# A change to a kernel

A Trainium2 kernel in raw Bass. Each change is traced through the code before it is run; then its result is given, and at the end why.

## The inputs

The reference program's inputs, by name, type and shape:

~~~text
x: float32 [3125, 128]
src: int32 [103125]
dst: int32 [103125]
edge_attr_16: float32 [103125, 16]
edge_weight: float32 [103125]
L0_gnn_W1: float32 [128, 128]
L0_gnn_b1: float32 [128]
L0_gnn_W2: float32 [128, 128]
L0_gnn_b2: float32 [128]
L0_gnn_eps: float32 []
L1_gnn_W1: float32 [128, 128]
L1_gnn_b1: float32 [128]
L1_gnn_W2: float32 [128, 128]
L1_gnn_b2: float32 [128]
L2_gnn_W1: float32 [128, 128]
L2_gnn_att_src1: float32 [8, 16]
L2_gnn_att_dst1: float32 [8, 16]
L2_gnn_b1: float32 [128]
L2_gnn_W2: float32 [128, 128]
L2_gnn_att_src2: float32 [1, 128]
L2_gnn_att_dst2: float32 [1, 128]
L2_gnn_b2: float32 [128]
L3_gnn_Ws: float32 [5, 128, 128]
L3_gnn_bs: float32 [5, 128]
L3_gnn_ews: float32 [5, 128, 16]
L3_gnn_ebs: float32 [5, 128]
~~~

## The kernel

This version passes the check below. Parts that the changes do not touch are left out, as marked.

~~~python
from contextlib import ExitStack, contextmanager
import concourse.bass as bass
from concourse import mybir
F32 = mybir.dt.float32
BF16 = mybir.dt.bfloat16
I16 = mybir.dt.int16
I32 = mybir.dt.int32
ALU = mybir.AluOpType
ACT = mybir.ActivationFunctionType
AX_X = mybir.AxisListType.X
P = 128
N_NODES = 3125
N_EDGES = 103125
D = 128
FE = 16
TILES = -(-N_NODES // P)
NP = TILES * P
STRIP = 5
STRIPS = TILES // STRIP
CS = 3
SW = STRIP * P
BANK = 512
# ... lines 23 to 27 left out
PAIR = 2
RE = 1024
RP = 102
ROWS = RP * RE // ROW
ROW_TILES = -(-ROWS // P)
WD = 2
TW = P // WD
WINDOWS = TILES * TW
LIVE_WINDOWS = -(-N_NODES // WD)
KEYS = WD * TILES
BW = 8
QW = 4
QUADS = 5
HOTS = 3
EC = 36
# ... lines 43 to 48 stand in the diff
CW = CB * CBANKS
HEADS = 8
HC = D // HEADS
LAYERS = 5
# ... lines 53 to 60 left out
LIVE = N_NODES + 1
RISE = 2.0 ** 40
CHUNKS = ((0, 6), (6, 12), (12, 18), (18, TILES))
V_PARTS = tuple((lo, lo + PERIOD) for lo in range(0, TILES, PERIOD))
assert CW >= N_NODES and TILES % STRIP == 0 and RP * RE >= N_EDGES + SLOTS * ROW
assert E_SLAB - EC * P >= N_EDGES and E_SLAB > RP * RE
class Memory:
# ... lines 68 to 70 left out
    def sb(self, name, shape, dtype):
        return self.ctx.enter_context(self.nc.sbuf_tensor(f"{self.phase}_{name}", shape, dtype))
    def ps(self, name, shape, dtype=F32):
        return self.ctx.enter_context(self.nc.psum_tensor(f"{self.phase}_{name}", shape, dtype))
    def sem(self, name):
        self.sems.append(self.nc.alloc_semaphore(f"{self.phase}_{name}"))
        return self.sems[-1]
# ... lines 78 to 82 left out
class Chain:
    def __init__(self, eng, sem, before=0):
        self.eng, self.sem, self.n, self.before = eng, sem, 0, before
    def __call__(self, ins):
        self.n += 1
        ins.then_inc(self.sem, 1)
        self.eng.wait_ge(self.sem, self.before + self.n)
# ... lines 90 to 103 left out
def halves(w):
    return [(0, BANK), (BANK, w)]
def edge_records(nc, a, k):
    with ExitStack() as ctx:
        m = Memory(nc, ctx, "rec")
        src, dst, after = (m.sb(n, [RP, RE], I32) for n in ("src", "dst", "after"))
        w, rest = m.sb("w", [RP, RE], F32), m.sb("rest", [RP, RE], F32)
# ... lines 111 to 116 left out
        one = m.sb("one", [1, 1], F32)
# ... lines 118 to 122 left out
        row = m.sb("row", [1, WINDOWS], F32)
# ... lines 124 to 126 left out
        pS = m.ps("pS", [TW, TILES])
        loaded, lasts, iotas, eps_in, stored = (m.sem(n) for n in ("loaded", "lasts", "iotas", "eps_in", "stored"))
        parts, weights, masks, tile_counted, flagged, turned, chain, row_out, scaled, gaps_done = (
            m.sem(n) for n in ("parts", "weights", "masks", "tile_counted", "flagged", "turned", "chain", "row_out",
                               "scaled", "gaps_done"))
# ... lines 132 to 134 left out
            def _(sp):
                sp.dma_start(last_i[:, :], a["row_last"]).then_inc(lasts, 16)
                for t, v in ((src, a["src"][0:RP * RE]), (dst, a["dst"][0:RP * RE]), (w, a["w"][0:RP * RE]),
                             (after, a["dst"][1:RP * RE + 1])):
                    sp.dma_start(t[:, :], v.rearrange("(p e) -> p e", e=RE)).then_inc(loaded, 16)
                sp.dma_start(eps[:, :], a["eps"].partition_broadcast(P)).then_inc(eps_in, 16)
                sp.wait_ge(parts, 2)
                sp.wait_ge(weights, 4)
                sp.dma_start(k.records.rearrange("(p r) f -> p r f", p=RP),
                             rec[:, :, :].rearrange("p (r e) f -> p r (e f)", e=ROW)).then_inc(stored, 16)
                sp.wait_ge(stored, 16)
# ... lines 146 to 162 left out
            def _(act):
                act.wait_ge(loaded, 64)
                nc.scalar.activation(rec[:, :, 3], w[:, :], ACT.Copy).then_inc(weights, 1)
                act.wait_ge(weights, 2)
                nc.scalar.activation(rec[:, :, 4], rest[:, :], ACT.Copy).then_inc(weights, 1)
                act.wait_ge(tile_counted, ROW_TILES)
                nc.scalar.activation(row[:, :].rearrange("p (b n) -> p b n", b=4), pC[:, :, 0:quarter],
                                     ACT.Copy).then_inc(row_out, 1)
# ... lines 171 to 272 left out
    shape = [P, n // PAIR, KEYS, PAIR]
# ... lines 274 to 279 left out
        ins = dve.tensor_tensor(key_hot[:, :, 1 + f], key_hot[:, :, 0], weight.broadcast_to(shape), ALU.mult)
# ... lines 281 to 285 left out
        ins = pe.matmul(out[:, KEYS:2 * KEYS], low_hot, key_hot[:, f, :], start=False, stop=f == PARTS,
                        skip_group_check=True)
# ... lines 288 to 302 left out
        slab_in, stored = ([m.sem(f"{n}{s}") for s in (0, 1)] for n in ("slab_in", "stored"))
        x_in, keyed, turned, tabs, hot0, hots, quads = (
            m.sem(n) for n in ("x_in", "keyed", "turned", "tabs", "hot0", "hots", "quads"))
# ... lines 306 to 324 left out
        def part_of(n, part):
            return (pw[:, n % QUADS, 0:QW * 2 * KEYS].rearrange("p (w f j) -> p w f j", w=QW, f=2)[:, :, part]
                    .rearrange("p w (t a) -> p a w t", t=WD))
        with nc.Block() as block:
            @block.sync
            def _(sp):
                sp.dma_start(k.x[:, :, :], a["x"].rearrange("(t p) f -> p t f", p=P)).then_inc(x_in, 16)
                for t in range(TILES):
                    sp.wait_ge(v_ready, t + 1)
                    sp.dma_start(k.vT[:, t * P:(t + 1) * P], v[:, t % 2, :]).then_inc(stored[t % 2], 16)
                for s in (0, 1):
                    sp.wait_ge(stored[s], 16 * len(range(s, TILES, 2)))
            @block.gpsimd
            def _(pool):
                for t in range(TILES):
                    if t > 1:
                        pool.wait_ge(turned, t - 1)
                    for j in range(SLOTS):
                        pool.indirect_dma_start(slab[:, t % 2, j * ROW:(j + 1) * ROW, :].rearrange("p e f -> p (e f)"),
                                                None, k.records,
                                                bass.IndirectOffsetOnAxis(ap=k.rows[:, t, j:j + 1], axis=0)
                                                ).then_inc(slab_in[t % 2], 16)
# ... lines 347 to 448 left out
        prev, v = m.sb("prev", [P, BW * WD], F32), m.sb("v", [P, BW * WD], F32)
# ... lines 450 to 452 left out
        moved, idx_ready, slab_in, gathered, keyed, turned, tabs, hot0, hots = (
            m.sem(n) for n in ("moved", "idx_ready", "slab_in", "gathered", "keyed", "turned", "tabs", "hot0", "hots"))
        taken, multiplied, weighted, summed, contracted, prev_in, v_ready, stored = (
            m.sem(n) for n in ("taken", "multiplied", "weighted", "summed", "contracted", "prev_in", "v_ready",
                               "stored"))
# ... lines 458 to 475 left out
        def part_of(part):
            return pw[:, :, part * KEYS:(part + 1) * KEYS].rearrange("p w (t a) -> p a w t", t=WD)
# ... lines 478 to 493 left out
                loops(sp, "sp", nothing, nothing, batch, nothing)
# ... lines 495 to 542 left out
            def _(act):
                def tile(p, t, i, n):
                    act.wait_ge(turned, i + 2)
                    act.wait_ge(hots, n + 1)
                    nc.scalar.activation(tab[:, :, :], pT[:, :, :], ACT.Copy).then_inc(tabs, 1)
                def batch(t, b, i, n):
                    act.wait_ge(multiplied, n + 2)
                    act.wait_ge(contracted, n + 1)
                    nc.scalar.activation(wt[:, :, :, :], part_of(1), ACT.Copy).then_inc(weighted, 1)
                loops(act, "act", nothing, tile, batch, nothing)
# ... lines 553 to 579 left out
def flat(ap):
    return ap.rearrange("p t f -> p (t f)")
# ... lines 582 to 597 left out
        y, sq, out, rest = (m.sb(n, [P, STRIP, D], F32) for n in ("y", "sq", "out", "rest"))
# ... lines 599 to 605 left out
        chain, normed, stored, split = (m.sem(n) for n in ("chain", "normed", "stored", "split"))
# ... lines 607 to 632 left out
            def _(pool):
                for i in range(STRIPS):
                    pool.wait_ge(normed, i + 1)
                    split_strip(pool, split, out, rest, parts, i)
# ... lines 637 to 691 left out
def split_strip(pool, done, x, rest, parts, i):
    link = Chain(pool, done, i * SPLIT_STEPS)
    at = slice(i * STRIP, (i + 1) * STRIP)
    link(pool.tensor_copy(parts[:, 0, at, :], x[:, :, :]))
    link(pool.tensor_tensor(rest[:, :, :], x[:, :, :], parts[:, 0, at, :], ALU.subtract))
    link(pool.tensor_copy(parts[:, 1, at, :], rest[:, :, :]))
    link(pool.tensor_tensor(parts[:, 2, at, :], rest[:, :, :], parts[:, 1, at, :], ALU.subtract))
    assert link.n == SPLIT_STEPS
def aggregate_strip(pe, pA, k, parts, i, features_ready=None, edge_terms=None):
# ... lines 701 to 712 stand in the diff
                                    .rearrange("p a n -> p (a n)"),
                                    start=False, stop=False, skip_group_check=True)
    if edge_terms:
        edge_terms()
    return pe.matmul(pA[:, 0:1], k.zeros[:, 0:P], k.zeros[:, 0:1], start=False, stop=True,
                     skip_group_check=True)
def mean_layer(nc, a, k, parts):
    with ExitStack() as ctx:
        m = Memory(nc, ctx, "mean")
        wT = m.sb("wT", [P, 2, D], F32)
        b1, b2 = m.sb("b1", [P, 1], F32), m.sb("b2", [P, D], F32)
# ... lines 724 to 731 stand in the diff
        places = m.sb("places", [P, P, EG], BF16)
        feat, left = m.sb("feat", [P, 2, EB, FE], F32), m.sb("left", [P, 2, EB, FE], F32)
# ... lines 734 to 743 stand in the diff
        turned, cs_ready, cs_used, agg_out, deg_out = (
            m.sem(n) for n in ("turned", "cs_ready", "cs_used", "agg_out", "deg_out"))
# ... lines 746 to 752 stand in the diff
        half = SW // 2
        FIRST, HIDDEN, SECOND, ROOT = 2, 4, 6, 10
        FINISH, LOAD, STORE = 6, 12, 20
        HB = EC // EB
# ... lines 757 to 759 left out
        def part_of(n, part):
            return eparts[:, n % 2, :, 1 + FE * part:1 + FE * (part + 1)]
        with nc.Block() as block:
            @block.sync
            def _(sp):
                def edges(t):
                    return sp.value_load(k.bases[0:1, t:t + 1], min_val=0, max_val=E_SLAB - EC * P)
                def load_dst(t):
                    if t > 1:
                        sp.wait_ge(hots, (t - 1) * HB)
                    sp.dma_start(dst[:, t % 2, :], a["dst"][bass.ds(edges(t), EC * P)]
                                 .rearrange("(p c) -> p c", c=EC)).then_inc(dst_in[t % 2], 16)
                def load_batch(n):
# ... lines 773 to 776 left out
                        sp.wait_ge(lower, n - 1)
# ... lines 778 to 786 stand in the diff
                for j in (0, 1):
                    sp.dma_start(w[:, j, :], a[f"w{j + 1}_1"]).then_inc(consts, 16)
                with nc.allow_non_contiguous_dma(reason="one value per partition"):
# ... lines 790 to 793 left out
                sp.dma_start(x[:, :, :], strip_of(k.x1, 0)).then_inc(loaded, 16)
# ... lines 795 to 811 stand in the diff
                    link = Chain(dve, deg_out, i * 2)
# ... lines 813 to 819 left out
                    dve.tensor_tensor(aggT[:, :], aggT[:, :], rdeg[:, :], ALU.mult).then_inc(aggT_ready, 1)
# ... lines 821 to 837 left out
                def match(n):
                    t, b = divmod(n, HB)
                    if b == 0:
                        dve.wait_ge(dst_in[t % 2], 16 * (t // 2 + 1))
                        dve.tensor_scalar(key[:, t % 2, 0:EC], dst[:, t % 2, :], float(t * P), None,
                                          ALU.subtract).then_inc(keyed, 1)
                        dve.wait_ge(keyed, t + 1)
                    if n > 1:
                        dve.wait_ge(chunks, n - 1)
                    shape = [P, (EB + 1) // EG, P, EG]
                    of = key[:, t % 2, b * EB:(b + 1) * EB + 1].rearrange("p (g c) -> p g c", c=EG)
                    dve.tensor_tensor(hot[:, n % 2], places[:, :, :].unsqueeze(1).broadcast_to(shape),
# ... lines 850 to 860 stand in the diff
                dve.wait_ge(made, 3)
                match(0)
                dve.wait_ge(w_turned, 1)
                dve.tensor_copy(wT[:, :, :], flatB[:, 0:2 * D].rearrange("p (j f) -> p j f", j=2)).then_inc(w_ready, 1)
# ... lines 865 to 934 left out
            def _(pe):
# ... lines 936 to 947 left out
                def add(n):
# ... lines 949 to 954 left out
                    for part in (0, 1, 2, None):
                        for h in (0, 1):
                            stat = ones[:, :] if part is None else parts[:, part, t, :]
                            ins = pe.matmul((pD if part is None else pA)[:, h, 0:half], stat,
                                            cs[:, n % CS, h * half:(h + 1) * half],
                                            start=t == 0 and part in (0, None), stop=t == TILES - 1 and part in (2, None),
                                            skip_group_check=True)
                    ins.then_inc(cs_used, 1)
                def batch(n):
                    t, b = divmod(n, HB)
                    pe.wait_ge(hots, n + 1)
                    pe.wait_ge(low, n + 1)
# ... lines 967 to 973 stand in the diff
                def first(i):
# ... lines 975 to 1002 left out
def rest_of_sums(nc, a, k):
    with ExitStack() as ctx:
        m = Memory(nc, ctx, "rsum")
        feat, left = m.sb("feat", [P, EB, FE], F32), m.sb("left", [P, EB, FE], F32)
        dst, key = m.sb("dst", [P, EB], I32), m.sb("key", [P, EB], F32)
        tile_at = m.sb("tile_at", [P, TILES], F32)
# ... lines 1009 to 1021 stand in the diff
            with eng.Fori(0, eng.value_load(k.passes[0:1, 8:9], min_val=1, max_val=ROWS // 128 + 2)) as p:
                before(p)
                with eng.Fori(0, eng.value_load(k.passes[0:1, 10:11], min_val=1, max_val=TILES)) as t:
                    with eng.Fori(0, eng.value_load(k.passes[0:1, 11:12], min_val=1, max_val=EC // EB)) as b:
                        body(t, b, eng.snap(done))
                        eng.reg_add(done, done, 1)
        def nothing(p):
            pass
# ... lines 1030 to 1056 stand in the diff
                          allow_small_or_imprecise_dtypes=True)
                pool.iota(iota[:, :], [[1, P]], base=0, channel_multiplier=0,
# ... lines 1059 to 1073 stand in the diff
                    for step, (to, ins) in enumerate((
                            (f[0], (feat, None)), (left[:, :, :], (feat, f[0])),
                            (f[1], (left, None)), (f[2], (left, f[1])))):
                        if step:
                            dve.wait_ge(part, n * (STEPS - 1) + (step + 1))
                            dve.nop(nofuse=True)
                        if ins[1] is None:
                            dve.tensor_copy(to, ins[0][:, :, :]).then_inc(part, 1)
                        else:
                            dve.tensor_tensor(to, ins[0][:, :, :], ins[1], ALU.subtract).then_inc(part, 1)
                    dve.wait_ge(keyed, n + 1)
                    dve.nop(nofuse=True)
                    for c in range(EB):
                        ins = dve.tensor_scalar(hot[:, c, :], iota[:, :], key[:, c:c + 1], None, ALU.is_equal)
# ... lines 1088 to 1097 stand in the diff
                    pe.wait_ge(hots, n + 1)
# ... lines 1099 to 1112 stand in the diff
        m = Memory(nc, ctx, f"lin{g.n}")
        w = m.sb("w", [P, D], F32)
# ... lines 1115 to 1120 left out
        consts, ones_set, turned, xT_ready, xh, tab_ready, terms, chain = (
            m.sem(n) for n in ("consts", "ones_set", "turned", "xT_ready", "xh", "tab_ready", "terms", "chain"))
        loaded, stored = ([m.sem(f"{n}{s}") for s in (0, 1)] for n in ("loaded", "stored"))
# ... lines 1124 to 1205 left out
        rows = m.sb("rows", [TILES, len(shares), heads, P], F32)
        pT = m.ps("pT", [TILES, len(shares), 2 * BANK])
        turned, ready, stored = m.sem("turned"), m.sem("ready"), m.sem("stored")
        with nc.Block() as block:
            @block.tensor
            def _(pe):
                with on_path(pe, k, path):
                    for i, (j, _) in enumerate(shares):
                        by_head = g.att[:, j, :].rearrange("p (t h) -> p h t", h=heads)
                        for h in range(heads):
                            ins = pe.transpose(pT[:, i, h * P:(h + 1) * P], by_head[:, h, :], k.ident[:, :])
                    ins.then_inc(turned, 1)
            @block.scalar
            def _(act):
                with on_path(act, k, path):
                    act.wait_ge(turned, 1)
                    for i in range(len(shares)):
                        nc.scalar.activation(rows[:, i, :, :].rearrange("t h p -> t (h p)"),
                                             pT[:, i, 0:heads * P], ACT.Copy).then_inc(ready, 1)
            @block.sync
            def _(sp):
                with on_path(sp, k, path):
                    for i, (_, dram) in enumerate(shares):
                        sp.wait_ge(ready, i + 1)
                        sp.dma_start(dram.rearrange("h (t p) -> t h p", p=P), rows[:, i, :, :]).then_inc(stored, 16)
                    sp.wait_ge(stored, 16 * len(shares))
# ... lines 1232 to 1235 left out
        row = m.sb("row", [P, NP], F32)
# ... lines 1237 to 1239 left out
        one = m.sb("one", [P, 1], F32)
        bias_set, loaded, far_ready, far_used, kept = (
            m.sem(n) for n in ("bias_set", "loaded", "far_ready", "far_used", "kept"))
        with nc.Block() as block:
            @block.sync
            def _(sp):
                with on_path(sp, k, True):
                    with sp.Fori(0, heads) as h:
                        sp.wait_ge(far_used, h * TILES + 1)
                        sp.dma_start(row[:, :], g.src_rows[bass.ds(h, 1), :].rearrange("a n -> (a n)")
                                     .partition_broadcast(P)).then_inc(loaded, 16)
# ... lines 1251 to 1315 left out
        chain, ends_ready, turned, end_ready, spread = (
            m.sem(n) for n in ("chain", "ends_ready", "turned", "end_ready", "spread"))
# ... lines 1318 to 1335 left out
            def _(pe):
                pe.wait_ge(ends_ready, 1)
                for j in (0, 1):
                    ins = pe.transpose(pT[:, j, :], ends[:, j:j + 1], k.ident[:, :])
                ins.then_inc(turned, 1)
                pe.wait_ge(end_ready, 1)
                pe.matmul(pB[:, :], ones[:, :], end[:, 0:1], start=True, stop=True).then_inc(spread, 1)
# ... lines 1343 to 1346 left out
        identb = m.sb("identb", [P, P], BF16)
        made, turned, upper, lower = m.sem("made"), m.sem("turned"), m.sem("upper"), m.sem("lower")
# ... lines 1349 to 1433 left out
        sums = m.sb("sums", [P, STRIP, w1], F32)
        acc = m.ps("acc", [P, 2, 2 * BANK])
        tab_in, stored = m.sem("tab_in"), m.sem("stored")
        shares_in = [[m.sem(f"shares_in{s}{x}") for x in (0, 1)] for s in (0, 1)]
        exps, larger, weights, steps_done, acc_ready, acc_out = (
            m.sem(n) for n in ("exps", "larger", "weights", "steps_done", "acc_ready", "acc_out"))
# ... lines 1440 to 1548 left out
        row = m.sb("row", [P, NP], F32)
        e = m.sb("e", [P, SLOTS, SW], F32)
        near, far = m.sb("near", [P, TILES], F32), m.sb("far", [P, TILES], F32)
        sums = m.sb("sums", [P, 2, STRIP, w1], F32)
        acc = m.ps("acc", [P, 2, 2 * BANK])
        tab_in, row_in = ([m.sem(f"{n}{i}") for i in range(STRIPS)] for n in ("tab_in", "row_in"))
        stored = [m.sem(f"stored{x}") for x in (0, 1)]
        near_ready, far_ready, exps, weights, steps_done, acc_out = (
            m.sem(n) for n in ("near_ready", "far_ready", "exps", "weights", "steps_done", "acc_out"))
# ... lines 1558 to 1590 left out
            def _(act):
                nc.scalar.activation(near[:, :], g.att[:, 0, :], ACT.Exp, bias=k.top[:, 2:3]).then_inc(near_ready, 1)
                act.wait_ge(far_ready, 1)
                for j in range(STRIPS):
                    act.wait_ge(row_in[j], 16)
                    def step(n, s, slot):
                        act.wait_ge(steps_done, n + 1)
                        act.nop(nofuse=True)
                        nc.scalar.activation(e[:, slot, :], row[:, j * SW:(j + 1) * SW], ACT.Exp,
                                             bias=far[:, bass.ds(s, 1)]).then_inc(exps, 1)
                    each_step(act, step, j)
# ... lines 1602 to 1648 left out
    PER_BANK = BANK // (2 * half)
    groups = range(TILES // PER_BANK)
# ... lines 1651 to 1655 left out
        row = m.sb("row", [P, LIVE], F32)
        mask = m.sb("mask", [P, MASKS, LIVE], BF16)
        v = m.sb("v", [P, TILES, 3, 3, w1], BF16)
        rest = m.sb("rest", [P, V_PARTS[0][1], 2, w1], F32)
# ... lines 1660 to 1662 left out
        row_in, tab_in, stored = [m.sem(f"row_in{x}") for x in range(len(CHUNKS))], m.sem("tab_in"), m.sem("stored")
# ... lines 1664 to 1855 left out
def gat_nodes(nc, a, k, g, parts):
    heads, hc, first = g.heads, D // g.heads, g.n == 1
    with ExitStack() as ctx:
        m = Memory(nc, ctx, f"post{g.n}")
        b = m.sb("b", [P, D], F32)
        y, sq, rest = (m.sb(n, [P, STRIP, D], F32) for n in ("y", "sq", "rest"))
        x, out = (m.sb(n, [P, 2, STRIP, D], F32) for n in ("x", "out"))
        sums = m.sb("sums", [P, 2, heads, STRIP, hc + 1], F32)
# ... lines 1864 to 1867 left out
        x_in, sums_in, stored = ([m.sem(f"{n}{s}") for s in (0, 1)] for n in ("x_in", "sums_in", "stored"))
        with nc.Block() as block:
# ... lines 1870 to 1891 left out
                def _(pool):
                    for i in range(STRIPS):
                        pool.wait_ge(normed, i + 1)
                        split_strip(pool, split, out[:, i % 2], rest, parts, i)
            @block.scalar
            def _(act):
                for i in range(STRIPS):
                    act.wait_ge(to_act, i + 1)
                    if first:
                        nc.scalar.activation(sq[:, :, :], sq[:, :, :], ACT.Exp).then_inc(from_act, 1)
                    else:
                        nc.scalar.activation(st[:, 2, :], st[:, 1, :], ACT.Sqrt).then_inc(from_act, 1)
            @block.vector
            def _(dve):
                links = 3 if first else 3 + NORM_LINKS
                dve.wait_ge(consts, 16)
                for i in range(STRIPS):
# ... lines 1909 to 1938 left out
                    else:
                        normalize(link, act_link, dve, y[:, :, :], sq[:, :, :], st, out[:, i % 2]).then_inc(normed, 1)
                    assert link.n == links, link.n
def sage_layers(nc, a, k, out_dram, first_parts):
# ... lines 1943 to 1965 stand in the diff
        def layers(eng, fn):
            with eng.Fori(0, LAYERS // 2) as u:
# ... lines 1968 to 1981 stand in the diff
                    sp.dma_start(b[:, par, :], a["bs"][at].rearrange("a d -> (a d)").partition_broadcast(P)
# ... lines 1983 to 1989 stand in the diff
                            sp.dma_start(x, strip_of(k.x3, i)).then_inc(x_in, 16)
                            if i:
                                sp.dma_start(strip_of(out_dram, i - 1), out).then_inc(stored, 16)
                layers(sp, one)
# ... lines 1994 to 2018 stand in the diff
                        def features_ready(s):
                            if i == 0:
# ... lines 2021 to 2043 stand in the diff
                def one(l, par, is_last):
                    def split(i):
                        it = l * STRIPS + i
# ... lines 2047 to 2050 left out
                        act.wait_ge(y_ready, it + 2)
                        nc.scalar.activation(parts[1 - par][:, 0, i * STRIP:(i + 1) * STRIP, :], y[:, :, :],
                                             ACT.Relu).then_inc(high, 1)
                        act.wait_ge(rest, it + 1)
                        nc.scalar.activation(parts[1 - par][:, 1, i * STRIP:(i + 1) * STRIP, :], y[:, :, :],
# ... lines 2056 to 2062 stand in the diff
                            split(i - 1)
                    split(STRIPS - 1)
                layers(act, one)
            @block.vector
            def _(dve):
                links = 1 + NORM_LINKS
                def one(l, par, is_last):
                    for i in range(STRIPS):
                        it = l * STRIPS + i
                        dve.wait_ge(lin, it + 2)
# ... lines 2073 to 2081 left out
                        if is_last:
# ... lines 2083 to 2091 left out
                            normalize(link, act_link, dve, y[:, :, :], sq, st, out).then_inc(normed, 1)
                            assert link.n == links, link.n
                            continue
                        dve.wait_ge(high, it + 1)
                        dve.scalar_tensor_tensor(out=y[:, :, :], in0=y[:, :, :], scalar=0.0,
                                                 in1=parts[1 - par][:, 0, i * STRIP:(i + 1) * STRIP, :],
                                                 op0=ALU.max, op1=ALU.subtract).then_inc(rest, 1)
                        dve.wait_ge(middle, it + 1)
                        dve.tensor_tensor(parts[1 - par][:, 2, i * STRIP:(i + 1) * STRIP, :], y[:, :, :],
                                          parts[1 - par][:, 1, i * STRIP:(i + 1) * STRIP, :],
# ... lines 2102 to 2109 stand in the diff
        pass
    g = G()
    g.n, g.heads, g.x, g.out = n, heads, x_dram, out_dram
    g.table = nc.dram_tensor(f"table{n}", [heads, P, TILES, D // heads + 1], F32).ap()
    g.sums = nc.dram_tensor(f"att_sums{n}", [heads, P, TILES, D // heads + 1], F32).ap()
# ... lines 2115 to 2117 left out
    g.dst_rows = [nc.dram_tensor(f"dst_rows{n}{x}", [heads, NP], F32).ap() for x in (0, 1)]
# ... lines 2119 to 2137 left out
def program(nc, a, out):
    class K:
        pass
    k = K()
    with ExitStack() as ctx:
# ... lines 2143 to 2149 stand in the diff
        k.rdeg = m.sb("rdeg", [P, TILES], F32)
        k.wide = m.sb("wide", [1, 1], I32)
        k.top = m.sb("top", [P, 4], F32)
        k.made = m.sem("made")
        k.C = m.sb("C", [P, TILES, NP], BF16)
        with ExitStack() as lists:
            ml = Memory(nc, lists, "l")
            k.passes = ml.sb("passes", [1, 12], I32)
            k.bases = ml.sb("bases", [1, TILES], I32)
            with ExitStack() as edge:
# ... lines 2160 to 2163 left out
                k.rows = me.sb("rows", [TW, TILES, SLOTS], I32)
                k.own = me.sb("own", [P, P], F32)
                k.identb = me.sb("identb", [P, P], BF16)
                edge_records(nc, a, k)
# ... lines 2168 to 2173 stand in the diff
                mean_layer(nc, a, k, parts)
            rest_of_sums(nc, a, k)
# ... lines 2176 to 2210 left out
~~~

## The check

Each version is built for the chip and then run in the instruction-level simulator with its race detector on. The run must end, and the outputs must be finite and agree with the reference within bounds. A version can fail by a data race, a semaphore race, a deadlock, NaN or inf, wrong values, a read of memory that it has not written, or a refusal by the build. The simulator fills memory that was never written with NaN and refuses most reads of bytes that still belong to an earlier tile. The race detector takes semaphore waits and drains, with what follows from them, as order. Queue order serves between TensorE's matmuls and transposes, except in the row-tile case below; on another engine it does not order a compute instruction's write after an earlier compute instruction's read, whatever the distance. It also counts as data races, when nothing orders them, two engines on one PSUM bank and 32-partition quadrant, reads included; two matmuls from different row tiles of one tiling mode into one bank and quadrant; and two Pool instructions in which different Q7 cores both read or both write the same 16 partitions, the cores being counted from each operand's start partition. A wait on an engine's compute instruction covers its earlier compute instructions. Most reads of SBUF or PSUM bytes last written under another tensor's name are refused, padding included.

## Change 1, to the kernel above

~~~diff
--- before.py
+++ after.py
@@ -43,6 +43,8 @@
 EB = 9
 EG = 2
 ER = 3 * FE + 1
+E1 = FE + 1
+ES = 2 * 3 * E1
 E_SLAB = 24 * EC * P
 CB = 448
 CBANKS = 7
@@ -701,12 +703,13 @@
     for lo, _ in halves(SW):
         pe.matmul(pA[:, lo:lo + 1], k.zeros[:, 0:P], k.zeros[:, 0:1], start=True, stop=False,
                   skip_group_check=True)
+    live = min(SW, N_NODES - i * SW)
     with pe.Fori(0, STRIPS) as s:
         if features_ready:
             features_ready(s)
         for t in range(STRIP):
             for part in range(3):
-                for lo, hi in halves(SW):
+                for lo, hi in halves(live):
                     ins = pe.matmul(pA[:, lo:hi],
                                     parts[:, part, bass.ds(s * STRIP + t, 1), :].rearrange("p a f -> p (a f)"),
                                     k.C[:, bass.ds(s * STRIP + t, 1), bass.ds(i * SW + lo, hi - lo)]
@@ -724,8 +727,8 @@
         ones = m.sb("ones", [P, P], BF16)
         identb = m.sb("identb", [P, P], BF16)
         cs = m.sb("cs", [P, CS, SW], BF16)
-        x, y, sq, out = (m.sb(n, [P, STRIP, D], F32) for n in ("x", "y", "sq", "out"))
-        w = sq[:, 0:2, :]
+        x, y, out = (m.sb(n, [P, STRIP, D], F32) for n in ("x", "y", "out"))
+        sq, w = out, out[:, 0:2, :]
         aggT, hT = m.sb("aggT", [P, SW], F32), m.sb("hT", [P, SW], F32)
         rdeg = hT
         st = m.sb("st", [P, 3, STRIP], F32)
@@ -734,10 +737,8 @@
         dst, key = m.sb("dst", [P, 2, EC], I32), m.sb("key", [P, 2, EC + 1], BF16)
         eparts = m.sb("eparts", [P, 2, EB, ER], BF16)
         hot = m.sb("hot", [P, 2, (EB + 1) // EG, P, EG], BF16)
-        sums = m.sb("sums", [ER, P], F32)
-        loops = m.sb("loops", [ER, 1], F32)
         pT = m.ps("pT", [P, 2 * BANK], BF16)
-        pE = m.ps("pE", [ER, P])
+        pE = m.ps("pE", [P, ER])
         pA, pD, pB = (m.ps(n, [P, 2, BANK]) for n in ("pA", "pD", "pB"))
         flatB = pB.rearrange("p b n -> p (b n)")
         consts, loaded, w_turned, w_ready, made = (m.sem(n) for n in ("consts", "loaded", "w_turned", "w_ready", "made"))
@@ -746,7 +747,6 @@
         aggT_ready, p1, hT_ready, p2, added = (m.sem(n) for n in ("aggT_ready", "p1", "hT_ready", "p2", "added"))
         chain, var, std, normed, stored = (m.sem(n) for n in ("chain", "var", "std", "normed", "stored"))
         feat_in, dst_in = ([m.sem(f"{n}{s}") for s in (0, 1)] for n in ("feat_in", "dst_in"))
-        sums_stored = m.sem("sums_stored")
         high, lower, middle, low = (m.sem(n) for n in ("high", "lower", "middle", "low"))
         keyed, hots, chunks, sums_out = (m.sem(n) for n in ("keyed", "hots", "chunks", "sums_out"))
         steps = [(i, t) for i in range(STRIPS) for t in range(TILES)]
@@ -778,9 +778,6 @@
                     sp.dma_start(feat[:, n % 2], a["edge_attr"][bass.ds(edges(t), EC * P), :]
                                  .rearrange("(p c) f -> p c f", c=EC)[:, b * EB:(b + 1) * EB, :]
                                  ).then_inc(feat_in[n % 2], 16)
-                def store_sums(t):
-                    sp.wait_ge(sums_out, t + 1)
-                    sp.dma_start(k.edgeT[:, t * P:(t + 1) * P], sums[:, :]).then_inc(sums_stored, 16)
                 def store_strip(i):
                     sp.wait_ge(normed, i + 1)
                     sp.dma_start(strip_of(k.x2, i), out[:, :, :]).then_inc(stored, 16)
@@ -795,17 +792,13 @@
                 for n, (i, t) in enumerate(with_batch):
                     if n + 2 < len(with_batch):
                         load_batch(n + 2)
-                    if n % HB == 2 and n > HB:
-                        store_sums(n // HB - 1)
                     if t == LOAD and i:
                         sp.wait_ge(added, i)
                         sp.dma_start(x[:, :, :], strip_of(k.x1, i)).then_inc(loaded, 16)
                     if t == STORE and i:
                         store_strip(i - 1)
-                store_sums(TILES - 1)
                 store_strip(STRIPS - 1)
                 sp.wait_ge(stored, 16 * STRIPS)
-                sp.wait_ge(sums_stored, 16 * TILES)
             @block.vector
             def _(dve):
                 def mean(i):
@@ -850,11 +843,10 @@
                                       of.unsqueeze(2).broadcast_to(shape), ALU.is_equal).then_inc(hots, 1)
                 def finish_sums(t):
                     dve.wait_ge(chunks, (t + 1) * HB)
-                    if t:
-                        dve.wait_ge(sums_stored, 16 * t)
-                    dve.tensor_scalar(sums[:, :], pE[:, :], loops[:, :], None, ALU.add).then_inc(sums_out, 1)
+                    dve.tensor_scalar(k.esum[:, t, 0:1], pE[:, 0:1], 1.0, None, ALU.add)
+                    dve.tensor_reduce(k.esum[:, t, 1:E1], pE[:, 1:ER].rearrange("p (j f) -> p f j", j=3), AX_X,
+                                      ALU.add).then_inc(sums_out, 1)
                 dve.tensor_copy(identb[:, :], k.ident[:, :]).then_inc(made, 1)
-                dve.tensor_copy(loops[:, :], k.ident[0:ER, 0:1])
                 dve.memset(eparts[:, :, :, 0:1], 1.0)
                 dve.memset(key[:, :, EC:EC + 1], 0.0)
                 dve.memset(ones[:, :], 1.0).then_inc(made, 1)
@@ -967,7 +959,7 @@
                     if t and b == 0:
                         pe.wait_ge(sums_out, t)
                     for c in range(EB):
-                        ins = pe.matmul(pE[:, :], eparts[:, n % 2, c, :], hot[:, n % 2, c // EG, :, c % EG],
+                        ins = pe.matmul(pE[:, :], hot[:, n % 2, c // EG, :, c % EG], eparts[:, n % 2, c, :],
                                         start=b == 0 and c == 0, stop=b == HB - 1 and c == EB - 1,
                                         skip_group_check=True)
                     ins.then_inc(chunks, 1)
@@ -1009,13 +1001,24 @@
         iota = m.sb("iota", [P, P], BF16)
         eparts = m.sb("eparts", [P, EB, ER], BF16)
         hot = m.sb("hot", [P, EB, P], BF16)
-        prev, sums = m.sb("prev", [ER, P], F32), m.sb("sums", [ER, P], F32)
-        row, one = m.sb("row", [1, NP], F32), m.sb("one", [1, 1], F32)
-        pE, pD = m.ps("pE", [ER, P]), m.ps("pD", [P, TILES])
-        made, moved, loaded, keyed, part, hots, chunks, summed, stored, row_in, turned = (
-            m.sem(n) for n in ("made", "moved", "loaded", "keyed", "part", "hots", "chunks", "summed", "stored",
-                               "row_in", "turned"))
+        more = m.sb("more", [P, E1], F32)
+        ew = m.sb("ew", [P, LAYERS, E1], F32)
+        erest, wrest = m.sb("erest", [P, TILES, E1], F32), m.sb("wrest", [P, LAYERS, E1], F32)
+        estack = m.sb("estack", [P, TILES, 2, 3, E1], BF16)
+        wstack = m.sb("wstack", [P, LAYERS, 3, 3, E1], BF16)
+        identb = m.sb("identb", [P, P], BF16)
+        eT = m.sb("eT", [ES, NP], BF16)
+        wT, wT2 = m.sb("wT", [ES, LAYERS, D], BF16), m.sb("wT2", [ES // 2, LAYERS, D], BF16)
+        pE = m.ps("pE", [P, ER])
+        pS = m.ps("pS", [ES, 4, 2 * BANK], BF16)
+        pW, pW2 = m.ps("pW", [ES, 2 * BANK], BF16), m.ps("pW2", [ES // 2, 2 * BANK], BF16)
+        made, moved, loaded, keyed, part, hots, chunks, got, summed = (
+            m.sem(n) for n in ("made", "moved", "loaded", "keyed", "part", "hots", "chunks", "got", "summed"))
+        ew_in, e_parts, w_parts, e_turned, w_turned, e_out, w_out, stored = (
+            m.sem(n) for n in ("ew_in", "e_parts", "w_parts", "e_turned", "w_turned", "e_out", "w_out", "stored"))
         STEPS = 5
+        PER_BANK = 2 * BANK // P
+        groups = [(lo, min(TILES, lo + PER_BANK)) for lo in range(0, TILES, PER_BANK)]
         def loops(eng, name, before, body):
             done = eng.alloc_register(f"rsum_done_{name}")
             eng.reg_mov(done, 0)
@@ -1030,27 +1033,29 @@
         with nc.Block() as block:
             @block.sync
             def _(sp):
-                sp.sem_inc(stored, 16)
+                sp.sem_inc(summed, 1)
+                with nc.allow_non_contiguous_dma(reason="rows of 64 bytes"):
+                    sp.dma_start(ew[:, :, 0], a["ebs"].rearrange("l d -> d l")).then_inc(ew_in, 16)
+                    sp.dma_start(ew[:, :, 1:E1], a["ews"].rearrange("l d f -> d l f")).then_inc(ew_in, 16)
                 def before(p):
                     sp.wait_ge(moved, p + 1)
                     sp.nop(nofuse=True)
                 def body(t, b, n):
-                    sp.wait_ge(stored, n * 16 + 16)
+                    sp.wait_ge(summed, n + 1)
                     sp.nop(nofuse=True)
                     at = sp.value_load(k.bases[0:1, bass.ds(t, 1)], min_val=0, max_val=E_SLAB - EC * P)
                     sp.dma_start(feat[:, :, :], a["edge_attr"][bass.ds(at, EC * P), :]
                                  .rearrange("(p c) f -> p c f", c=EC)[:, bass.ds(b * EB, EB), :]).then_inc(loaded, 16)
                     sp.dma_start(dst[:, :], a["dst"][bass.ds(at, EC * P)]
                                  .rearrange("(p c) -> p c", c=EC)[:, bass.ds(b * EB, EB)]).then_inc(loaded, 16)
-                    sp.dma_start(prev[:, :], k.edgeT[:, bass.ds(t * P, P)]).then_inc(loaded, 16)
-                    sp.wait_ge(summed, n + 1)
-                    sp.nop(nofuse=True)
-                    sp.dma_start(k.edgeT[:, bass.ds(t * P, P)], sums[:, :]).then_inc(stored, 16)
-                    sp.wait_ge(stored, n * 16 + 32)
-                    sp.nop(nofuse=True)
                 loops(sp, "sp", before, body)
-                sp.dma_start(row[:, :], k.edgeT[0:1, :]).then_inc(row_in, 16)
-                sp.wait_ge(row_in, 16)
+                for i, (lo, hi) in enumerate(groups):
+                    sp.wait_ge(e_out, i + 1)
+                    sp.dma_start(k.edgeT[:, lo * P:hi * P], eT[:, lo * P:hi * P]).then_inc(stored, 16)
+                sp.wait_ge(w_out, 2)
+                sp.dma_start(k.ewT, wT[:, :, :]).then_inc(stored, 16)
+                sp.dma_start(k.ewT2, wT2[:, :, :]).then_inc(stored, 16)
+                sp.wait_ge(stored, 16 * (len(groups) + 2))
             @block.gpsimd
             def _(pool):
                 pool.iota(tile_at[:, :], [[P, TILES]], base=0, channel_multiplier=0,
@@ -1059,15 +1064,15 @@
                           allow_small_or_imprecise_dtypes=True).then_inc(made, 1)
             @block.vector
             def _(dve):
-                dve.memset(one[:, :], 1.0)
+                dve.tensor_copy(identb[:, :], k.ident[:, :]).then_inc(made, 1)
                 dve.memset(eparts[:, :, 0:1], 1.0).then_inc(part, 1)
-                dve.wait_ge(made, 1)
+                dve.wait_ge(made, 2)
                 def before(p):
                     dve.tensor_scalar(k.bases[:, :], k.bases[:, :], float(EC * P), float(E_SLAB - EC * P), ALU.add,
                                       ALU.min).then_inc(moved, 1)
                 def body(t, b, n):
                     f = [eparts[:, :, 1 + FE * j:1 + FE * (j + 1)] for j in range(3)]
-                    dve.wait_ge(loaded, n * 48 + 48)
+                    dve.wait_ge(loaded, n * 32 + 32)
                     dve.nop(nofuse=True)
                     dve.tensor_scalar(key[:, :], dst[:, :], tile_at[:, bass.ds(t, 1)], None,
                                       ALU.subtract).then_inc(keyed, 1)
@@ -1088,10 +1093,39 @@
                     ins.then_inc(hots, 1)
                     dve.wait_ge(chunks, n + 1)
                     dve.nop(nofuse=True)
-                    dve.tensor_tensor(sums[:, :], pE[:, :], prev[:, :], ALU.add).then_inc(summed, 1)
+                    dve.tensor_copy(more[:, 0:1], pE[:, 0:1])
+                    dve.tensor_reduce(more[:, 1:E1], pE[:, 1:ER].rearrange("p (j f) -> p f j", j=3), AX_X,
+                                      ALU.add).then_inc(got, 1)
+                    dve.wait_ge(got, n + 1)
+                    dve.nop(nofuse=True)
+                    of = k.esum[:, bass.ds(t, 1), :].rearrange("p a f -> p (a f)")
+                    dve.tensor_tensor(of, of, more[:, :], ALU.add).then_inc(summed, 1)
+                    dve.wait_ge(summed, n + 2)
+                    dve.nop(nofuse=True)
                 loops(dve, "dve", before, body)
-                dve.wait_ge(turned, 1)
-                dve.reciprocal(k.rdeg[:, :], pD[:, :])
+                dve.reciprocal(k.rdeg[:, :], k.esum[:, :, 0])
+                def in_parts(sem, x, rest, part_of, times):
+                    link = Chain(dve, sem)
+                    twice = x.unsqueeze(2).broadcast_to([P, x.shape[1], times, E1])
+                    rest_twice = rest.unsqueeze(2).broadcast_to([P, x.shape[1], times, E1])
+                    link(dve.tensor_copy(part_of(0), twice))
+                    link(dve.tensor_tensor(rest, x, part_of(0)[:, :, 0, :], ALU.subtract))
+                    link(dve.tensor_copy(part_of(1), rest_twice))
+                    link(dve.tensor_tensor(part_of(2), rest_twice, part_of(1), ALU.subtract))
+                in_parts(e_parts, k.esum[:, :, :], erest[:, :, :], lambda j: estack[:, :, :, j, :], 2)
+                dve.wait_ge(ew_in, 32)
+                in_parts(w_parts, ew[:, :, :], wrest[:, :, :], lambda j: wstack[:, :, j, :, :], 3)
+            @block.scalar
+            def _(act):
+                for i, (lo, hi) in enumerate(groups):
+                    act.wait_ge(e_turned, i + 1)
+                    nc.scalar.activation(eT[:, lo * P:hi * P], pS[:, i, 0:(hi - lo) * P], ACT.Copy).then_inc(e_out, 1)
+                act.wait_ge(w_turned, 1)
+                nc.scalar.activation(wT[:, :, :], pW[:, 0:LAYERS * D].rearrange("p (l d) -> p l d", d=D),
+                                     ACT.Copy).then_inc(w_out, 1)
+                act.wait_ge(w_turned, 2)
+                nc.scalar.activation(wT2[:, :, :], pW2[:, 0:LAYERS * D].rearrange("p (l d) -> p l d", d=D),
+                                     ACT.Copy).then_inc(w_out, 1)
             @block.tensor
             def _(pe):
                 def body(t, b, n):
@@ -1099,14 +1133,22 @@
                     pe.wait_ge(part, n * (STEPS - 1) + STEPS)
                     pe.nop(nofuse=True)
                     for c in range(EB):
-                        ins = pe.matmul(pE[:, :], eparts[:, c, :], hot[:, c, :], start=c == 0, stop=c == EB - 1)
+                        ins = pe.matmul(pE[:, :], hot[:, c, :], eparts[:, c, :], start=c == 0, stop=c == EB - 1)
                     ins.then_inc(chunks, 1)
                 loops(pe, "pe", nothing, body)
-                pe.wait_ge(row_in, 16)
-                pe.nop(nofuse=True)
-                for t in range(TILES):
-                    ins = pe.matmul(pD[:, t:t + 1], row[0:1, t * P:(t + 1) * P], one[:, :], start=True, stop=True)
-                ins.then_inc(turned, 1)
+                pe.wait_ge(made, 2)
+                pe.wait_ge(e_parts, 4)
+                for i, (lo, hi) in enumerate(groups):
+                    for t in range(lo, hi):
+                        ins = pe.transpose(pS[:, i, (t - lo) * P:(t - lo + 1) * P],
+                                           estack[:, t].rearrange("p w j f -> p (w j f)"), identb[:, :])
+                    ins.then_inc(e_turned, 1)
+                pe.wait_ge(w_parts, 4)
+                for to, j0, j1 in ((pW, 0, 2), (pW2, 2, 3)):
+                    for l in range(LAYERS):
+                        ins = pe.transpose(to[:, l * D:(l + 1) * D],
+                                           wstack[:, l, j0:j1].rearrange("p j w f -> p (j w f)"), identb[:, :])
+                    ins.then_inc(w_turned, 1)
 def gat_linear(nc, a, k, g):
     heads, hc = g.heads, D // g.heads
     with ExitStack() as ctx:
@@ -1943,23 +1985,19 @@
     with ExitStack() as ctx:
         m = Memory(nc, ctx, "sage")
         parts = [first_parts, m.sb("parts", [P, 3, TILES, D], BF16)]
-        ewT_all = m.sb("ewT_all", [ER, LAYERS, D], F32)
-        ewT = m.sb("ewT", [ER, 2, D], F32)
+        ewT, ewT2 = m.sb("ewT", [ES, LAYERS, D], BF16), m.sb("ewT2", [ES // 2, LAYERS, D], BF16)
         w, b = m.sb("w", [P, 2, D], F32), m.sb("b", [P, 2, D], F32)
-        edges = m.sb("edges", [ER, SW], F32)
+        edges = m.sb("edges", [ES, 2, SW], BF16)
         aggT = m.sb("aggT", [P, SW], F32)
         y = m.sb("y", [P, STRIP, D], F32)
-        ew = flat(y[:, :, :])[:, 0:LAYERS * ER].rearrange("p (l f) -> p l f", f=ER)
         st = m.sb("st", [P, 3, STRIP], F32)
         spare = parts[1].rearrange("p s t f -> p (s t f)").bitcast(F32)
         x, sq, out = (spare[:, n * SW:(n + 1) * SW].rearrange("p (t f) -> p t f", f=D) for n in range(3))
         pA = m.ps("pA", [P, 2, 2 * BANK])
         pO = m.ps("pO", [P, 2 * BANK])
-        pW = m.ps("pW", [ER, LAYERS, D])
-        loaded, ew_in, ew_turned, ew_ready, edges_in = (
-            m.sem(n) for n in ("loaded", "ew_in", "ew_turned", "ew_ready", "edges_in"))
+        loaded, ew_in = m.sem("loaded"), m.sem("ew_in")
+        edges_in = [m.sem(f"edges_in{x}") for x in (0, 1)]
         agg, aggT_ready, lin, y_ready = (m.sem(n) for n in ("agg", "aggT_ready", "lin", "y_ready"))
-        ew_slot = m.sem("ew_slot")
         high, rest, middle, low = (m.sem(n) for n in ("high", "rest", "middle", "low"))
         x_in, chain, var, std, normed, stored = (
             m.sem(n) for n in ("x_in", "chain", "var", "std", "normed", "stored"))
@@ -1968,14 +2006,17 @@
                 fn(u * 2, 0, False)
                 fn(u * 2 + 1, 1, False)
             fn(LAYERS - 1, 0, True)
+        def edge_slot(par, i):
+            return (par * STRIPS + i) % 2
+        def edge_count(l, par, i):
+            whole = (l - par) * STRIPS // 2 if isinstance(l, int) else None
+            ahead = (par * STRIPS + i) // 2 + 1
+            return (whole + ahead) * 16 if whole is not None else (l - par) * (STRIPS * 8) + ahead * 16
         with nc.Block() as block:
             @block.sync
             def _(sp):
-                with nc.allow_non_contiguous_dma(reason="rows of 64 bytes"):
-                    sp.dma_start(ew[:, :, 0], a["ebs"].rearrange("l d -> d l")).then_inc(ew_in, 16)
-                    for j in range(3):
-                        sp.dma_start(ew[:, :, 1 + FE * j:1 + FE * (j + 1)], a["ews"].rearrange("l d f -> d l f")
-                                     ).then_inc(ew_in, 16)
+                sp.dma_start(ewT[:, :, :], k.ewT).then_inc(ew_in, 16)
+                sp.dma_start(ewT2[:, :, :], k.ewT2).then_inc(ew_in, 16)
                 def one(l, par, is_last):
                     at = bass.ds(l, 1)
                     sp.dma_start(w[:, par, :], a["Ws"][at].rearrange("a f d -> (a f) d")).then_inc(loaded, 16)
@@ -1983,7 +2024,8 @@
                                  ).then_inc(loaded, 16)
                     for i in range(STRIPS):
                         sp.wait_ge(agg, l * STRIPS + (i + 1))
-                        sp.dma_start(edges[:, :], k.edgeT[:, i * SW:(i + 1) * SW]).then_inc(edges_in, 16)
+                        x01 = edge_slot(par, i)
+                        sp.dma_start(edges[:, x01, :], k.edgeT[:, i * SW:(i + 1) * SW]).then_inc(edges_in[x01], 16)
                         if is_last:
                             if i:
                                 sp.wait_ge(normed, i)
@@ -1994,25 +2036,19 @@
                 sp.wait_ge(normed, STRIPS)
                 sp.dma_start(strip_of(out_dram, STRIPS - 1), out).then_inc(stored, 16)
                 sp.wait_ge(stored, 16 * STRIPS)
-            @block.gpsimd
-            def _(pool):
-                pool.wait_ge(ew_ready, 1)
-                for l in range(LAYERS):
-                    if l > 1:
-                        pool.wait_ge(agg, (l - 1) * STRIPS + 1)
-                    pool.tensor_copy(ewT[:, l % 2, :], ewT_all[:, l, :]).then_inc(ew_slot, 1)
             @block.tensor
             def _(pe):
                 def linear(l, par, i):
                     it = l * STRIPS + i
                     pe.wait_ge(aggT_ready, it + 1)
                     pe.wait_ge(y_ready, it + 1)
+                    if i == 0:
+                        pe.wait_ge(loaded, l * 32 + 32)
                     for c in range(STRIP):
                         ins = pe.matmul(pO[:, c * P:(c + 1) * P], aggT[:, c * P:(c + 1) * P], w[:, par, :],
                                         start=True, stop=True)
                     ins.then_inc(lin, 1)
                 def one(l, par, is_last):
-                    pe.wait_ge(loaded, l * 32 + 32)
                     for i in range(STRIPS):
                         if i > 1:
                             pe.wait_ge(aggT_ready, l * STRIPS + (i - 1))
@@ -2021,23 +2057,22 @@
                                 pe.wait_ge(low, l * STRIPS + s + 1)
                                 pe.nop(nofuse=True)
                         def edge_terms():
-                            if i == 0:
-                                pe.wait_ge(ew_slot, l + 1)
-                            pe.wait_ge(edges_in, (l * STRIPS + i) * 16 + 16)
-                            for lo, hi in halves(SW):
-                                pe.matmul(pA[:, i % 2, lo:hi], ewT[:, par, :], edges[:, lo:hi],
-                                          start=False, stop=False, skip_group_check=True)
+                            at = edges[:, edge_slot(par, i), :]
+                            pe.wait_ge(ew_in, 32)
+                            pe.wait_ge(edges_in[edge_slot(par, i)], edge_count(l, par, i))
+                            pe.nop(nofuse=True)
+                            for of, rows in ((ewT, ES), (ewT2, ES // 2)):
+                                weights = of[:, bass.ds(l, 1), :].rearrange("p a d -> p (a d)")
+                                for lo, hi in halves(SW):
+                                    pe.matmul(pA[:, i % 2, lo:hi], weights, at[0:rows, lo:hi],
+                                              start=False, stop=False, skip_group_check=True)
                         aggregate_strip(pe, pA[:, i % 2], k, parts[par], i, features_ready,
                                         edge_terms).then_inc(agg, 1)
                         if i:
                             linear(l, par, i - 1)
                     linear(l, par, STRIPS - 1)
-                pe.sem_inc(agg, 1)
+                pe.sem_inc(agg, 2)
                 pe.sem_inc(lin, 1)
-                pe.wait_ge(ew_in, 64)
-                for l in range(LAYERS):
-                    ins = pe.transpose(pW[:, l, :], ew[:, l, :], k.ident[:, :])
-                ins.then_inc(ew_turned, 1)
                 layers(pe, one)
             @block.scalar
             def _(act):
@@ -2056,7 +2091,7 @@
                                              ACT.Copy).then_inc(middle, 1)
                     for i in range(STRIPS):
                         it = l * STRIPS + i
-                        act.wait_ge(agg, it + 2)
+                        act.wait_ge(agg, it + 3)
                         act.wait_ge(lin, it + 1)
                         nc.scalar.activation(aggT[:, :], pA[:, i % 2, 0:SW], ACT.Copy).then_inc(aggT_ready, 1)
                         if i:
@@ -2102,8 +2137,6 @@
                                           ALU.subtract).then_inc(low, 1)
                 dve.sem_inc(low, STRIPS)
                 dve.sem_inc(y_ready, 1)
-                dve.wait_ge(ew_turned, 1)
-                dve.tensor_copy(ewT_all[:, :, :], pW[:, :, :]).then_inc(ew_ready, 1)
                 layers(dve, one)
 def attention_sums(nc, a, k, n, heads, x_dram, out_dram):
     class G:
@@ -2143,7 +2176,9 @@
         m = Memory(nc, ctx, "k")
         k.records = nc.dram_tensor("records", [ROWS, FIELDS * ROW], BF16).ap()
         k.vT = nc.dram_tensor("vT", [D, NP], F32).ap()
-        k.edgeT = nc.dram_tensor("edgeT", [ER, NP], F32).ap()
+        k.edgeT = nc.dram_tensor("edgeT", [ES, NP], BF16).ap()
+        k.ewT = nc.dram_tensor("ewT", [ES, LAYERS, D], BF16).ap()
+        k.ewT2 = nc.dram_tensor("ewT2", [ES // 2, LAYERS, D], BF16).ap()
         k.x1, k.x2, k.h, k.x3 = (nc.dram_tensor(n, [NP, D], F32).ap() for n in ("x1", "x2", "h", "x3"))
         k.ident = m.sb("ident", [P, P], F32)
         k.zeros = m.sb("zeros", [P, P], BF16)
@@ -2168,6 +2203,7 @@
                 k.x = me.sb("x", [P, TILES, D], F32)
                 sweep_counts(nc, a, k)
                 rest_of_counts(nc, a, k)
+            k.esum = ml.sb("esum", [P, TILES, E1], F32)
             with ExitStack() as layers_0_1:
                 parts = Memory(nc, layers_0_1, "x1").sb("parts", [P, 3, TILES, D], BF16)
                 gin_nodes(nc, a, k, parts)
~~~

### Trace

1. The hunks, in order.
- Constants: `E1` = 17, `ES` = 102.
- `aggregate_strip`: columns are cut to `live`.
- `mean_layer` tiles: `sq` and `w` alias `out`, and `pE` becomes [P, 49]; `sums`, `loops` and `sums_stored` go.
- SP in `mean_layer` loses `store_sums`. `finish_sums` writes `k.esum`. The edge matmul swaps its operands.
- `rest_of_sums`: new `more`, `ew`, stacks, `eT`, `wT`, `wT2`, `pS`, `pW`, `pW2`. `summed` is the loop token. ACT and PE get transposes and copies.
- `sage_layers`: bf16 `ewT`, `ewT2` and two-slot `edges`; per-slot `edges_in`; the Pool block goes. `agg` starts at 2, ACT waits `it + 3`, and the `loaded` wait moves.
- `program`: bf16 DRAM tensors and `k.esum`.

2. Live columns. For i = 4, `live` = min(640, 3125 - 2560) = 565, so the second half is 512:565. Are columns 565:640 of `pA` left unwritten when ACT reads `0:SW`? `edge_terms` still runs `halves(SW)` with `start=False`. The opening zero matmul with `start=True` cleared the bank's bits, so the first edge matmul overwrites and the second adds. They are written.

3. Aliases in `mean_layer`. `w` is loaded into `out[:, 0:2, :]` and read by the PE transposes; DVE passes `dve.wait_ge(w_turned, 1)` before `wT` is copied. Can `sq` be written while the store of `out` is in flight? `store_strip(i - 1)` runs at t = 20 of strip i, and the wait on `stored` before the next normalisation lies in left-out lines. Nothing printed decides it.

4. Edge sums. `hot` as the stationary operand gives 128 node rows, and `eparts` gives 49 columns. `finish_sums` adds 1.0 to column 0, as the old `loops` did for row 0, and reduces 48 columns to 16. `esum` [P, 25, 17] is filled for every t before `rest_of_sums` reads it. `pE` is reused only after `pe.wait_ge(sums_out, t)`, and the unsignalled `tensor_scalar` is covered by the later reduce. Dropping the wait on `sums_stored` is sound, since its buffer is gone.

5. The `rest_of_sums` loop. SP increments `summed` to 1. At n = 0 SP waits 1 and loads; DVE waits `loaded` 32, computes, waits `got` 1, then raises `summed` to 2 and waits `n + 2` = 2. At n = 1 SP waits 2. DVE's increment depends on SP's load, so the two sources are ordered. `more` is rewritten only after the `summed` wait. `made` reaches 2 from Pool and DVE, and both waits ask for the full 2. Clean.

6. Transposes. `PER_BANK` = 8, so the groups are 0:8, 8:16, 16:24 and 24:25, one bank each in `pS`. Banks: 1 + 4 + 1 + 1 = 7. The outputs are bf16 runs of 128 elements, even and word-aligned, as the Trainium skill's PSUM page requires for each element to land in place. ACT reads bank i after `e_turned` i + 1 while PE writes other banks. `stored` is awaited at 16 * 6 = 96, matching six DMAs.

7. Do the rows match? `estack` rows run (copy, part of e, f); `wstack[:, l, 0:2]` rows run (part of w, copy, f). Both are 2 * 3 * 17 = 102. The third weight part has 51 rows and meets `at[0:51]`, the first copy's three parts. All nine products appear once.

8. `edges` slots in `sage_layers`. `edge_slot` is (par * 5 + i) % 2, which equals it % 2. For l = 3, par = 1, i = 4: slot 1, count 2 * 40 + (9 // 2 + 1) * 16 = 160, and odd strips 1 to 19 number ten, so 160 agrees. For l = 4, i = 0: whole = 10, ahead = 1, count 176; even strips 0 to 20 number eleven, so it agrees. DMA `it` waits `agg` >= it + 1; with an initial 2 this means it - 1 strips finished, the last being it - 2, the slot's former user. The double buffer is safe.

9. Other users of `agg`. ACT's wait becomes `it + 3`, which means strip it is complete. Good. On SP, `w[:, par]` and `b[:, par]` at layer l follow a wait that proves strip (l - 1, 2) complete. That strip was issued after `linear(l - 1, 0)`, which waited for `y_ready` of the previous layer. Those buffers are free.

10. Does the same SP wait guard anything else? In the last layer it stands before `sp.dma_start(x, strip_of(k.x3, i))`. There `x` is not its own buffer: `spare = parts[1].rearrange(...).bitcast(F32)` and `x` is its first 640 fp32 columns. These are the first 1280 bf16 elements, part 0 of tiles 0 to 9 of `parts[1]`.

11. Values at l = 4, i = 0. SP waits for `agg` >= 4 * 5 + 1 = 21. Before the change `agg` began at 1, so 20 strips (0 to 19) had finished, all of layer 3 included. Now `pe.sem_inc(agg, 2)` lets 21 be reached with 19 strips finished, 0 to 18. Strip 19 is l = 3, par = 1, i = 4, and calls `aggregate_strip(pe, pA[:, i % 2], k, parts[par], ...)` on `parts[1]`. Its Fori reads every tile and part, the bytes of `x` among them.

12. Could another wait order them? `if i: sp.wait_ge(normed, i)` is skipped at i = 0. The `w`, `b` and `edges` DMAs before it are issued without waiting for completion. SP waits on neither `aggT_ready` nor `lin`. PE's strip 19 waits on nothing that SP's `x` load raises. So the DMA write of `x` and strip 19's matmul reads of `parts[1]` are unordered. The old token count closed this, and the prefetch by one strip opened it.

13. Later strips of layer 4 are held by `normed`, and `sq` and `out` by DVE waiting on layer 4's `lin`, which follows strip 19 on PE. Only the first `x` load is exposed.

14. Forecast: the unseen order in step 3 is only possible. Step 12 holds on every run of the detector, because no wait chain links the two accesses. The printed lines show no cycle and no illegal operand. The expected first failure is a data race on `parts[1]` between SP's first `x` load and PE's last strip of layer 3.

Verdict before the run: it fails with a data race (chance of passing: 6 in 100).

### Result

The version failed with a data race.

~~~text
RaceCondition: Single-core race (core 0)
WRITE(sage_parts) without proper synchronization with prior op READ(sage_parts) which is PE instruction #22129, but this WRITE is only synchronized with PE instructions through #22120. The current op is SDMA packets on HWDGE queue of SP (qSPDynamicHW) engines 0,1,2,3,4,5,6,7,8,9,10,11,12,13,14,15 (#354 on engine 0).
Prior Instruction I-43125 :  PE Matmult out=[dt.float32@sage_pA_set+512:[[2048, 128], [1, 53]]] in=[dt.bfloat16@k_C_set:R[PE_tmp_43123][[80000, 128], [1, 53]], dt.bfloat16@sage_parts_set:R[PE_tmp_43116][[9600, 128], [1, 128]]] start_tensor_calc=False stop_tensor_calc=False tile_size=(128, 128) tile_position=(0, 0) 
Current Instruction I-40985 :  SP DMACopy out=[dt.float32@sage_parts_set:[[4800, 128], [128, 5], [1, 128]]] in=[dt.float32@x3_set:[[128, 128], [16384, 5], [1, 128]]] queue=qSPDynamicHW mode=Copy oob_is_err=True cce_op=AluOpType.bypass single_packet=False ant_dge_precooked=True  update:S[sage_x_in]+=16
~~~

## Trying a fix

Steps 10 to 12 found it: I-40985 is SP's first `x` load into `sage_parts`. The unsynchronised read is PE #22129, I-43125, whose 53 columns from 512 mark an `i` = 4 strip. SP's order reaches only PE #22120. The load alone needs `agg` at 22.

~~~diff
--- before.py
+++ after.py
@@ -2030,4 +2030,6 @@
                             if i:
                                 sp.wait_ge(normed, i)
+                            else:
+                                sp.wait_ge(agg, l * STRIPS + 2)
                             sp.dma_start(x, strip_of(k.x3, i)).then_inc(x_in, 16)
                             if i:
~~~

At `l` = 4 the new wait asks for 22, the initial 2 plus 20 strips, so strip 19 has finished reading `parts[1]`. Its `edges` and layer 4's `w`, `b` and first `edges` are issued earlier, so no cycle forms. PE's increments are in order, and the prefetch stays. What remains is a fault later in layer 4, or final values outside the bounds, which the stopped run could not show. Chance of passing: 89 in 100.

The patched version passed the check.

The pass confirms that the added wait closes the race and that no later fault showed in layer 4 or in the outputs; the patched version was not run on a chip. The patch cures the fault. It gives up only the overlap of the first `x` load with strip 19, and keeps the early `edges` load. A buffer of its own for `x` would also remove the conflict, if the space allows.

## Why change 1 failed

The deciding rule comes from the code and the message: when the last reader of a buffer is a compute instruction on another engine, a DMA may overwrite an alias of that buffer only after a wait, or a drain with what follows from it, that covers this reader. Before the change the `agg` count, which began at 1, gave that order. The Trainium skill's architecture overview calls unsynchronised concurrent access to the same memory a real hazard. On a chip the load could replace features that strip 19 has yet to multiply, giving wrong sums (not run).

The trace in hindsight. The trace's forecast was right. Steps 10 to 12 decided it, and they hold.

Step 3 rested on left-out lines about `sq` aliasing `out`. The patched version keeps that alias and passed, so under this checker the doubt is settled.

The same pass agrees with steps 2, 4 to 9 and 13 on the cut columns, edge sums, `summed` loop, transposes, row matching, `edges` slots and later strips. One added wait at i = 0 was enough, which fits step 13's finding that only the first `x` load was exposed.

To carry over. When a semaphore's starting value is raised so that a DMA can run one strip ahead, recount every other wait on it and every later instruction that relied on the same wait. Include loads into buffers that alias one still being read.
